# A change to a kernel

A Trainium2 kernel in raw Bass. Each change is traced through the code before it is run; then its result is given, and at the end why.

## The inputs

From the reference program:

~~~python
kernel_name = 'mk_prb_d1_jaxref_r4_4ffff2'
~~~

The reference program's inputs, by name, type and shape:

~~~text
L0_attn_x: float32 [16, 512, 256]
L0_attn_log_lambda: float32 [64]
L0_attn_B_w: float32 [64, 256]
L0_attn_C_w: float32 [256, 64]
L0_attn_D_skip: float32 [256]
L0_attn_ssm_norm_w: float32 [256]
L0_attn_ffn_norm_w: float32 [256]
L0_attn_w1: float32 [688, 256]
L0_attn_w2: float32 [256, 688]
L0_attn_w3: float32 [688, 256]
L0_ffn_gate_w: float32 [32, 256]
L0_ffn_gate_bias: float32 [32]
L0_ffn_w_gate: float32 [32, 128, 256]
L0_ffn_w_up: float32 [32, 128, 256]
L0_ffn_w_down: float32 [32, 256, 128]
L0_ffn_sh_gate: float32 [256, 256]
L0_ffn_sh_up: float32 [256, 256]
L0_ffn_sh_down: float32 [256, 256]
~~~

## The kernel

This version passes the check below. Parts that the changes do not touch are left out, as marked.

~~~python
from contextlib import ExitStack
import concourse.bass as bass
from concourse import mybir
P = 128
F32 = mybir.dt.float32
BF16 = mybir.dt.bfloat16
U32 = mybir.dt.uint32
ALU = mybir.AluOpType
ACT = mybir.ActivationFunctionType
AX_X = mybir.AxisListType.X
ds = bass.ds
D = 256
DC = D // P
N_STATE = 64
D_FF = 688
FT = -(-D_FF // P)
# ... lines 17 to 22 left out
SHARED = 256
# ... lines 24 to 28 left out
GT = 4
G = GT * P
class Steps:
    def __init__(self, eng, sem):
        self.eng, self.sem, self.n = eng, sem, 0
# ... lines 34 to 38 left out
def build(nc, x, log_lambda, BT, CT, D_skip, ssm_w, ssm_w_col, ffn_w_col, w13T, w2T, gateT, gate_bias, wexp,
          shguT, shdT, out):
    T = x.shape[0]
    NT = T // P
    GROUPS = T // G
    HALVES = 2
    HT = NT // HALVES
# ... lines 46 to 57 left out
    CH = FT + SHARED // P
    FULL = (FT - 1) * P
    REST = D_FF - FULL
    UP_AT = 64
    GH = G // 2
    FIRST = HT // GT
    PICKED = float(2 ** 17 + 1)
    GONE = -9e29
    LATE = range(FIRST, GROUPS)
    PIECES = 8
    PIECE = HT // PIECES
    assert GROUPS == 16 and NT == 64 and CH == 8 and ALL % 2 == 0 and FIRST_HALF % 2 == 0
# ... lines 70 to 72 left out
    rinv_rows = nc.dram_tensor("rinv_rows", [NT, P], F32).ap()
# ... lines 74 to 76 left out
    with ExitStack() as ctx:
        def sb(name, shape, dt=F32):
            return ctx.enter_context(nc.sbuf_tensor(name, shape, dt))
        def sem(name):
            return ctx.enter_context(nc.semaphore(name))
# ... lines 82 to 99 left out
        w13 = sb("w13", [P, 2, DC, FULL])
        w13_last = sb("w13_last", [P, DC, UP_AT + REST])
        w2 = sb("w2", [P, FT, D])
        shgu = sb("shgu", [P, 2, DC, SHARED])
        shd = sb("shd", [P, SHARED // P, D])
# ... lines 105 to 111 left out
        loglam = sb("loglam", [2 * N_STATE, 1])
        lam = sb("lam", [2 * N_STATE, 1])
# ... lines 114 to 117 left out
        after = sb("after", [P, P], BF16)
# ... lines 119 to 166 left out
            return te(scores)[:, h * HT:(h + 1) * HT, :]
        ARENA = 9472
        arena = sb("arena", [P, ARENA])
        at[0] = 0
        def take(n):
            at[0] += n
            assert at[0] <= ARENA
            return arena[:, at[0] - n:at[0]]
        xT = take(DC * G).rearrange("p (c n) -> p c n", c=DC)
        bu = take(GH)
        hs = take(G)[:, 0:GH]
        x1 = take(GT * D).rearrange("p (t d) -> p t d", d=D)
        z = take(GT * D).rearrange("p (t d) -> p t d", d=D)
        at_zT = at[0]
        zT = take(DC * G).rearrange("p (c n) -> p c n", c=DC)
        at_h = at[0]
        HR = 3
        h = [take(G) for _ in range(HR)]
        gate = [take(G) for _ in range(2)]
        part_early = [take(GT * D).rearrange("p (t d) -> p t d", d=D) for _ in range(2)]
        assert at[0] == ARENA
# ... lines 188 to 194 stand in the diff
        eg = [take(2 * P).rearrange("p (s n) -> p s n", n=P) for _ in range(2)]
        assert at[0] <= at_zT
        at[0] = at_zT
        ey = [take(2 * D).rearrange("p (s d) -> p s d", d=D) for _ in range(RING)]
        wgu = [take(4 * INNER * 2).rearrange("p (s w) -> p s w", s=2) for _ in range(2)]
        eh = [take(2 * P).rearrange("p (s n) -> p s n", n=P) for _ in range(2)]
        xn_late = big[:, 0:GT * D].rearrange("p (t d) -> p t d", d=D)
        part_late = [big[:, (1 + j) * GT * D:(2 + j) * GT * D].rearrange("p (t d) -> p t d", d=D) for j in range(3)]
        ps = ctx.enter_context(nc.psum_tensor("ps", [P, 8, 512], F32))
        x_loaded = sems("x_loaded", 4)
# ... lines 205 to 210 stand in the diff
        dve_step = sem("dve_step")
        act_step = sem("act_step")
        var_ready = sem("var_ready")
        std_ready = sem("std_ready")
        nmr_ready = sem("nmr_ready")
        a0_xn_dve = sem("a0_xn_dve")
        a0_xn_act = sem("a0_xn_act")
        a0_xposed = sem("a0_xposed")
        a0_xT_ready = sem("a0_xT_ready")
        a0_products_ready = sem("a0_products_ready")
        a0_lT_ready = sem("a0_lT_ready")
        a0_logits_ready = sem("a0_logits_ready")
        logits_kept = sem("logits_kept")
        ms_x_ready = sem("ms_x_ready")
        scores_ready = sem("scores_ready")
        rms_x_ready = sem("rms_x_ready")
        bT_folded = sem("bT_folded")
        skip_folded = sem("skip_folded")
        lam_spread = sem("lam_spread")
        w13_folded = sem("w13_folded")
        lam_ready = sem("lam_ready")
        sel_ready = sem("sel_ready")
        ranks_ready = sem("ranks_ready")
# ... lines 234 to 245 left out
        rinvT_ready = sem("rinvT_ready")
        rinv_stored = sems("rinv_stored", HALVES)
# ... lines 248 to 263 left out
        scattered = [sems(f"scattered{h_}_", PIECES) for h_ in range(HALVES)]
        wexp_loaded = sem("wexp_loaded")
        rows_loaded = sems("rows_loaded", RING)
        rposed = sem("rposed")
        rT_ready = sem("rT_ready")
        wgu_ready = sem("wgu_ready")
        wcol_ready = sem("wcol_ready")
        egu_ready = sem("egu_ready")
        eg_ready = sem("eg_ready")
        eh_ready = sem("eh_ready")
        ey_ready = sem("ey_ready")
        ey_act = sem("ey_act")
        ey_dve = sem("ey_dve")
        ey_stored = sems("ey_stored", RING)
        gathered = sems("gathered", DEEP)
        xT_stored = sem("xT_stored")
        zT_stored = sem("zT_stored")
        part_kept = sem("part_kept")
        xT_reloaded = sem("xT_reloaded")
        zT_reloaded = sem("zT_reloaded")
        part_reloaded = sem("part_reloaded")
        part_loaded = sems("part_loaded", RING)
        summed = sem("summed")
# ... lines 287 to 293 stand in the diff
        WEXP_LOADS = 1 + 1 + PIECES
        def hidden_rows(s):
            return slice(0, P) if s < CH - 1 else slice(UP_AT, UP_AT + REST)
        def state_rows(half):
            return slice(half * N_STATE, (half + 1) * N_STATE)
        def rest_rows(half):
# ... lines 300 to 305 stand in the diff
            if g > FIRST:
                return xn_late
            return rows_of[g // 8][:, g % 8 * GT:(g % 8 + 1) * GT, 0:D]
        def x_of(g):
            return xr[g % 4]
        def part_of(g):
            return part_late[g % 3] if g in LATE else part_early[g % 2]
        def one_expert(n):
            return n < SAME or n >= ALL - LATE_SAME
        def pair_rows(of_tiles, n):
            return of_tiles[n * 2 * P:(n + 1) * 2 * P, :].rearrange("(s p) w -> p s w", p=P)
        def needs_second_half(n):
            return 2 * n + 1 >= OWN
        SUMS = 4
        def sum_after(n):
            return [(j // SUMS, j % SUMS) for j in range(HT * SUMS) if FIRST_HALF // 2 + 6 + j * 15 // 16 == n]
        def summed_after(n):
            return [i for i, j in sum_after(n) if j == SUMS - 1]
        def results_stored(eng, pairs):
            for q in range(RING):
# ... lines 326 to 329 left out
        def store_pads(eng, half):
            lo, hi = ((OWN - 1, FIRST_HALF), (FIRST_HALF, LATE_PAIRS_AT))[half]
            eng.dma_start(sorted_rows[lo * P:hi * P, :].rearrange("(t p) w -> p t w", p=P),
                          pad_row.unsqueeze(1).to_broadcast([P, hi - lo, ROW])).then_inc(padded[half], 16)
        @block.sync
        def _(sp):
            def load_x(n, g):
                sp.dma_start(xr[n % 4], group_rows(x, g)).then_inc(x_loaded[n % 4], 16)
            def load_x_a0(n):
                if n >= 4:
                    sp.wait_ge(a0_xn_dve, min(n - 3, FIRST))
                    sp.wait_ge(a0_xn_act, n - 3)
                load_x(n, n % GROUPS)
            for n in range(6):
                load_x_a0(n)
            for dst, src in ((bT[:, :, :], BT), (ssmw_col[:, :], ssm_w_col),
                             (skip_w[:, :], D_skip.partition_broadcast(P)),
                             (ssmw_row, ssm_w.partition_broadcast(P)),
                             (loglam[state_rows(0), :], log_lambda.rearrange("(n a) -> n a", a=1)),
                             (loglam[state_rows(1), :], log_lambda.rearrange("(n a) -> n a", a=1)),
# ... lines 350 to 377 stand in the diff
                sp.wait_ge(te_ready, 1)
                sp.dma_start(te_dram.rearrange("k (p c) -> p k c", c=TE_C), te_u[:, :, :]).then_inc(te_stored, 16)
                sp.wait_ge(te_stored, 16)
                for k in range(2):
                    sp.dma_start(te_row[:, k * NTILE:(k + 1) * NTILE], te_dram[k:k + 1, 0:NTILE]
                                 ).then_inc(te_loaded, 16)
            def load_wexp(lo, hi):
                sp.dma_start(big[:, lo:hi], wexp[:, lo:hi]).then_inc(wexp_loaded, 16)
            def store_part(g):
                sp.wait_ge(part_ready, g + 1)
                sp.dma_start(group_rows(parts, g), part_of(g)).then_inc(part_stored[g % 2], 16)
            for g in range(FIRST - 1):
                if g + 4 <= FIRST:
                    sp.wait_ge(x_used, g + 1)
                    load_x(g + 4, g + 4)
                store_part(g)
                if g + 2 == FIRST:
                    sp.wait_ge(rinv_stored[1], 16)
                sp.wait_ge(bu_scaled, g + 1)
                load_rinv(g + 2)
                if g == 5:
                    turn_tile_experts()
                    sp.wait_ge(slots_ready, HALVES * SLOT_PIECES)
# ... lines 401 to 467 left out
            for g in LATE:
                for t in range(GT):
                    if g > FIRST:
                        store_out((g - 1) * GT + t)
                    if t == 2 and g + 5 < GROUPS:
                        sp.wait_ge(x_used, g + 2)
                        load_x(g + 5, g + 5)
                    if t == 2 and g + 3 < GROUPS:
                        sp.wait_ge(bu_scaled, g + 2)
                        load_rinv(g + 3)
            for t in range(GT):
                store_out((GROUPS - 1) * GT + t)
# ... lines 480 to 482 left out
        def _(pool):
# ... lines 484 to 487 left out
            nc.gpsimd.memset(w13_last[:, :, REST:UP_AT], 0.0)
# ... lines 489 to 506 left out
            pool.wait_ge(small_loaded, 16 * SMALL)
# ... lines 508 to 510 left out
            nc.gpsimd.tensor_tensor(skip_w[:, :], skip_w[:, :], ssmw_row, ALU.mult).then_inc(skip_folded, 1)
            pool.wait_ge(lam_ready, 1)
            nc.gpsimd.tensor_scalar(lam_b[:, :], lam_b[:, :], lam[:, :], None, ALU.mult).then_inc(lam_spread, 1)
            pool.wait_ge(consts_loaded, 16 * CONSTS)
            for c in range(DC):
                for m in range(2):
                    nc.gpsimd.tensor_scalar(w13[:, m, c, :], w13[:, m, c, :], ffnw_col[:, c:c + 1], None, ALU.mult)
                last = nc.gpsimd.tensor_scalar(w13_last[:, c, :], w13_last[:, c, :], ffnw_col[:, c:c + 1], None, ALU.mult)
            last.then_inc(w13_folded, 1)
            for half in range(HALVES):
                pool.wait_ge(padded[half], 16)
                for t in range(HT):
                    if t % SLOT_PIECE == 0:
                        pool.wait_ge(slots_ready, half * SLOT_PIECES + t // SLOT_PIECE + 1)
# ... lines 525 to 530 left out
            for half in range(HALVES):
# ... lines 532 to 542 left out
        def _(act):
# ... lines 544 to 551 left out
                act.wait_ge(nmr_ready, g + 1)
                for t in range(GT // 2 if g < FIRST else 0, GT):
                    i = g * GT + t
                    last = nc.scalar.activation(xn_a0(g)[:, t, :], xr[g % 4][:, t, :],
                                                ACT.Identity, bias=nmr[:, i:i + 1], scale=rstd[:, i:i + 1])
                last.then_inc(a0_xn_act, 1)
            def xn_a0(g):
                return rows_of[g // 8][:, g % 8 * GT:(g % 8 + 1) * GT, 0:D]
            def a0_copy(g):
                act.wait_ge(a0_xposed, g + 1)
                for c in range(DC):
                    last = nc.scalar.activation(a0_xT[g % 2][:, c, :], ps[:, 2 + 2 * (g % 2) + c, :], ACT.Copy)
                last.then_inc(a0_xT_ready, 1)
            def a0_copy_products(g):
                act.wait_ge(a0_products_ready, g + 1)
                nc.scalar.activation(a0_lT[g % 2], ps[:, 6, 0:P], ACT.Copy).then_inc(a0_lT_ready, 1)
            def a0_rms(half):
                of_half = slice(half * HT, (half + 1) * HT)
                act.wait_ge(ms_x_ready, half + 1)
                nc.scalar.activation(rinv[:, of_half], rinv[:, of_half], ACT.Sqrt, bias=rms_eps[:, :]
                                     ).then_inc(rms_x_ready, 1)
# ... lines 573 to 584 stand in the diff
            def xT_copy(n):
                act.wait_ge(xposed, n + 1)
                for c in range(DC):
                    last = nc.scalar.activation(xT[:, c, :], ps[:, c, :], ACT.Copy)
                last.then_inc(xT_ready, 1)
            def rms_z(n):
                act.wait_ge(x1_ready, n + 1)
                for t in range(GT):
                    last = nc.scalar.activation(z[:, t, :], x1[:, t, :], ACT.Square, accum_out=ssz[:, t:t + 1])
                step.done(last)
                step.wait()
                nc.scalar.activation(ssz[:, :], ssz[:, :], ACT.Sqrt, bias=rms_eps[:, :], scale=1.0 / D
                                     ).then_inc(rms_z_ready, 1)
            def zT_copy(n):
                act.wait_ge(zposed, n + 1)
                for c in range(DC):
                    last = nc.scalar.activation(zT[:, c, :], ps[:, c, :], ACT.Copy)
                last.then_inc(zT_ready, 1)
            def gate_tile(g, s):
                c = CH * g + s
                act.wait_ge(gu_ready, c + 1)
                if c >= 2:
                    act.wait_ge(h_made, c - 1)
                m = P if s < CH - 1 else REST
                nc.scalar.activation(gate[s % 2][hidden_rows(s), :], ps[0:m, 2 + 2 * (s % 2), :], ACT.Silu
                                     ).then_inc(gate_ready, 1)
# ... lines 611 to 619 stand in the diff
            def make_scores(half):
                of_half = slice(half * HW, (half + 1) * HW)
# ... lines 622 to 627 stand in the diff
                    a0_copy(g + 1)
                if 0 <= g + 3 < GROUPS:
# ... lines 630 to 655 stand in the diff
                act.wait_ge(rposed, n + 1)
                nc.scalar.activation(rT[n % 2], ps[:, n % 2, :], ACT.Copy).then_inc(rT_ready, 1)
            def e_gate(n):
                act.wait_ge(egu_ready, n + 1)
                nc.scalar.activation(
                    eg[n % 2], ps[:, 2 + n % 2, 0:2 * P].rearrange("p (s i) -> p s i", s=2), ACT.Silu
                ).then_inc(eg_ready, 1)
            def e_out(n):
                act.wait_ge(wcol_ready, n + 1)
                act.wait_ge(ey_ready, n + 1)
                if n == 0:
                    act.wait_ge(zT_stored, 16)
                if n >= RING:
                    act.wait_ge(ey_stored[n % RING], 16 * (n // RING))
                nc.scalar.activation(ey[n % RING][:, 0, :], ps[:, 4 + 2 * (n % 2), 0:D], ACT.Copy,
                                     scale=wcol[:, n % RING, 0:1]).then_inc(ey_act, 1)
            act.wait_ge(te_loaded, 16 * 2)
            for par in range(2):
                act.wait_ge(part_stored[par], 16 * len(range(par, FIRST, 2)))
            rT_copy(0)
            for n in range(ALL):
# ... lines 677 to 682 left out
            for g in LATE:
                act_group(g, g + 1 < GROUPS)
        @block.vector
        def _(dve):
# ... lines 687 to 700 left out
            def normalise(dst, src, g, tiles):
                for t in range(tiles):
                    i = g * GT + t
                    last = tsc(dst[:, t, :], src[:, t, :], rstd[:, i:i + 1], nmr[:, i:i + 1], ALU.mult, ALU.add)
# ... lines 705 to 724 left out
            def r_pairs(half):
                dve.wait_ge(scores_ready, half + 1)
                dve.wait_ge(small_loaded, 16 * SMALL)
# ... lines 728 to 829 left out
            def r_slot_table(half):
                by_expert, past, past_full = (a.rearrange("p (e t) -> p e t", t=HT) for a in (work, wt, table))
                tt(past, by_expert, cut.unsqueeze(2).to_broadcast([P, E, HT]), ALU.is_ge)
                do(tt(past_full, by_expert, cut_part.unsqueeze(2).to_broadcast([P, E, HT]), ALU.is_ge))
                tt(past, past, apart.unsqueeze(2).to_broadcast([P, E, HT]), ALU.mult)
                do(tt(past_full, past_full, apart_part.unsqueeze(2).to_broadcast([P, E, HT]), ALU.mult))
                do(tt(wt, wt, table, ALU.add))
                do(tt(work, work, wt, ALU.add))
                do(tt(te(slot_t).rearrange("p t e -> p e t"), work.rearrange("p (e t) -> p e t", t=HT),
                      base.unsqueeze(2).to_broadcast([P, E, HT]), ALU.add))
            def r_top_slots(half, j):
                tiles = range(j * SLOT_PIECE, (j + 1) * SLOT_PIECE)
                for t in tiles:
                    last = nc.vector.max(top_slots[:, t * K:(t + 1) * K], te(slot_t)[:, t, :])
                do(last)
                of_piece = slice(j * SLOT_PIECE * K, (j + 1) * SLOT_PIECE * K)
                tsc(slots[:, half * HT:(half + 1) * HT, :].rearrange("p t k -> p (t k)")[:, of_piece],
                    top_slots[:, of_piece], -PICKED, None, ALU.add).then_inc(slots_ready, 1)
# ... lines 848 to 874 left out
                do(tsc(te_from, tile_f, late_tiles, float(NTILE), ALU.add, ALU.is_ge))
                count_ended(te_val, end_late)
                take_from()
                do(tsc(te_f, te_f, float(E - 1), None, ALU.min))
                tsc(te_u[:, 0, :], te_f, float(WEXP), None, ALU.mult)
                do(nc.vector.tensor_copy(te_u[:, 1, :], te_f))
                dve.sem_inc(te_ready, 1)
            def r_choice(half, k):
                if k == 0:
                    r_pairs(half)
                    r_groups()
                elif k == 1:
                    for s in range(1, 5):
                        r_ranks(s)
                elif k == 2:
                    for s in range(5, 8):
                        r_ranks(s)
                    r_mask()
                elif k < 7:
                    r_top8(k - 3)
# ... lines 895 to 906 stand in the diff
                if g == 3 and s == 3:
                    r_weights(1)
                if g == 5 and s == 0:
                    r_slot_table(1)
                elif g == 5 and s == 1:
                    for j in range(SLOT_PIECES):
                        r_top_slots(1, j)
                elif g == 5 and s == 2:
                    r_tile_experts()
            def route_late(g, s):
                if g in (3, 4) and s == 6:
                    r_slots(1, g - 3)
                if g == 4 and s == 7:
                    r_bases(1)
            def a1_norm(g):
                if g > FIRST:
                    dve.wait_ge(x_loaded[g % 4], 16 * ((GROUPS + g) // 4 + 1))
                    normalise(xn_late, x_of(g), g, GT).then_inc(xn_ready, 1)
            def bu_scale(n):
                dve.wait_ge(rinv_loaded[n % 2], 32 * (n // 2 + 1))
                dve.wait_ge(bu_ready, n + 1)
                tt(bu, ps[:, 0, 0:GH], rinv_b[:, n % 2, :], ALU.mult).then_inc(bu_scaled, 1)
            def scan(n):
                dve.wait_ge(bu_scaled, n + 1)
                do(nc.vector.tensor_tensor_scan(hs[state_rows(0), :], lam_b[state_rows(0), :], bu[state_rows(0), :], 0.0,
                                                ALU.mult, ALU.add))
                nc.vector.tensor_copy(carried[state_rows(1), :], hs[state_rows(0), GH - 1:GH]).then_inc(carry_ready, 1)
                dve.wait_ge(carry_ready, n + 1)
                nc.vector.tensor_tensor_scan(hs[state_rows(1), :], lam_b[state_rows(1), :], bu[state_rows(1), :],
                                             carried[state_rows(1), :], ALU.mult, ALU.add).then_inc(hs_ready, 1)
            def make_x1(n):
                for t in range(GT):
                    last = nc.vector.scalar_tensor_tensor(z[:, t, :], xn_of(n)[:, t, :],
                                                          rinv[:, n * GT + t:n * GT + t + 1],
                                                          skip_w[:, :], ALU.mult, ALU.mult)
                do(last)
                do(tt(z, z, xn_of(n), ALU.add))
                dve.wait_ge(y_ready, n + 1)
                for b in range(2):
                    last = tt(x1[:, 2 * b:2 * b + 2, :], z[:, 2 * b:2 * b + 2, :],
                              ps[:, b, :].rearrange("p (t d) -> p t d", d=D), ALU.add)
# ... lines 948 to 953 stand in the diff
            def make_z(n):
                dve.wait_ge(rms_z_ready, n + 1)
                do(nc.vector.reciprocal(rz[:, :], ssz[:, :]))
                for t in range(GT):
                    last = tsc(z[:, t, :], x1[:, t, :], rz[:, t:t + 1], None, ALU.mult)
                last.then_inc(z_ready, 1)
            def h_tile(g, s):
                c = CH * g + s
                at_p = hidden_rows(s)
                up = 3 + 2 * (s % 2) if s < CH - 1 else 2 + 2 * (s % 2)
                dve.wait_ge(gate_ready, c + 1)
                if c >= HR:
                    dve.wait_ge(down_done, c - HR + 1)
                if s < CH - 1:
                    last = tt(h[c % HR], gate[s % 2], ps[:, up, :], ALU.mult)
                else:
                    for half in range(2):
                        last = tt(h[c % HR][rest_rows(half), half_cols(half)], gate[s % 2][at_p, half_cols(half)],
                                  ps[at_p, up, half_cols(half)], ALU.mult)
                last.then_inc(h_made, 1)
# ... lines 974 to 983 left out
            def sum_step(i, j):
# ... lines 985 to 997 left out
                if i // GT < GROUPS - 1:
                    last.then_inc(summed, 1)
                else:
                    do(last)
            def combine(i):
                for j in range(SUMS):
                    sum_step(i, j)
            def finish_tiles():
                tiles = range((GROUPS - 1) * GT, NT)
                for i in tiles:
                    combine(i)
                dve.wait_ge(down_done, CH * GROUPS)
                for t, i in enumerate(tiles):
                    tt(gathered_at[place(i)][:, 0, :], gathered_at[place(i)][:, 0, :],
                       ps[:, 6 + t // 2, t % 2 * D:(t % 2 + 1) * D], ALU.add).then_inc(summed, 1)
            def dve_group(g, more):
                if more:
                    a1_norm(g + 1)
                for s in range(CH):
                    h_tile(g, s)
                    if g < FIRST:
# ... lines 1019 to 1031 stand in the diff
                if g < GROUPS - 1:
                    finish_part(g)
                else:
                    finish_tiles()
            for g in range(-4, GROUPS - 2):
                if g + 2 >= 0:
                    a0_normalise(g + 2)
                if g + 4 < GROUPS:
                    a0_stats(g + 4)
                if g + 2 in (7, 15):
                    a0_mean_square((g + 2) // 8)
                if g + 2 == 8:
                    a0_inverse(0)
                if g in (8, 9, 10, 11):
                    r_choice(0, g - 8)
                if g == 11:
                    bu_scale(0)
                    dve.wait_ge(lam_spread, 1)
                    scan(0)
                if g == 12:
                    r_choice(0, 4)
# ... lines 1053 to 1067 stand in the diff
            experts = [[dve.alloc_register(f"dve_expert{j}_{k}") for k in range(4)] for j in range(3)]
            def load_tables(n):
                dve.load(offsets[n // 2 % 3], te_row[0:1, 2 * n:2 * n + 4])
                dve.load(experts[n // 2 % 3], te_row[0:1, NTILE + 2 * n:NTILE + 2 * n + 4])
            def copy_weights(n):
                if n >= 2:
                    dve.wait_ge(egu_ready, n - 1)
                for s in range(1 if one_expert(n) else 2):
                    at_w = dve.snap(offsets[n // 2 % 3][2 * (n % 2) + s], min_val=0, max_val=(E - 1) * WEXP)
                    last = nc.vector.tensor_copy(wgu[n % 2][:, s, :], big[:, ds(at_w, 4 * INNER)])
                last.then_inc(wgu_ready, 1)
            def e_hidden(n):
                dve.wait_ge(eg_ready, n + 1)
                if n >= 2:
                    dve.wait_ge(ey_ready, n - 1)
                tt(eh[n % 2], eg[n % 2], ps[:, 2 + n % 2, 2 * P:].rearrange("p (s i) -> p s i", s=2),
                   ALU.mult).then_inc(eh_ready, 1)
            def e_out(n):
                dve.wait_ge(wcol_ready, n + 1)
                dve.wait_ge(ey_ready, n + 1)
                if n == 0:
# ... lines 1089 to 1124 left out
            for g in LATE:
                dve_group(g, g + 1 < GROUPS)
        @block.tensor
        def _(pe):
            mm, tp = nc.tensor.matmul, nc.tensor.transpose
            def a0_transpose(g):
                pe.wait_ge(a0_xn_dve, min(g + 1, FIRST))
                pe.wait_ge(a0_xn_act, g + 1)
                src = rows_of[g // 8][:, g % 8 * GT:(g % 8 + 1) * GT, 0:D]
                for c in range(DC):
                    for t in range(GT):
                        last = tp(ps[:, 2 + 2 * (g % 2) + c, t * P:(t + 1) * P], src[:, t, c * P:(c + 1) * P], ident[:, :])
                last.then_inc(a0_xposed, 1)
            def a0_router(g):
                pe.wait_ge(a0_xT_ready, g + 1)
                for c in range(DC):
                    for t in range(GT):
                        last = mm(ps[t * E:(t + 1) * E, 6, 0:P], gT[:, c, :], a0_xT[g % 2][:, c, t * P:(t + 1) * P],
                                  start=c == 0, stop=c == DC - 1, tile_position=(0, t * E))
                last.then_inc(a0_products_ready, 1)
            def a0_logits(g):
# ... lines 1146 to 1151 stand in the diff
                    last = tp(ps[0:HT, 7, 2 * P:3 * P], rinv[:, g // 8 * HT:(g // 8 + 1) * HT], ident[:, :])
                last.then_inc(a0_logits_ready, 1)
            def rank_product(half, b):
                cols = sel.rearrange("p (t e) -> p e t", e=E)[:, b * E // 2:(b + 1) * E // 2, :]
                at_bank = 4 + 2 * b if half == 0 else 0
                mm(ps[:, at_bank, :], ones_bf[:, :], cols, start=True, stop=True)
                mm(ps[:, at_bank + 1, :], after[:, :], cols, start=True, stop=True).then_inc(ranks_ready, 1)
            def transpose_group(src, posed):
                for c in range(DC):
                    for t in range(GT):
                        last = tp(ps[:, c, t * P:(t + 1) * P], src[:, t, c * P:(c + 1) * P], ident[:, :])
                last.then_inc(posed, 1)
            def transpose_x(n):
                if n > FIRST:
                    pe.wait_ge(xn_ready, n - FIRST)
                transpose_group(xn_of(n), xposed)
            def transpose_z(n):
                pe.wait_ge(z_ready, n + 1)
                transpose_group(z, zposed)
            def bu_product(n):
                pe.wait_ge(xT_ready, n + 1)
# ... lines 1173 to 1184 left out
            def gu_product(g, s):
                c0 = CH * g + s
                if c0 >= 2:
                    pe.wait_ge(h_made, c0 - 1)
                if s == CH - 1:
                    for c in range(DC):
                        last = mm(ps[0:UP_AT + REST, 2 + 2 * (s % 2), :], w13_last[:, c, :], zT[:, c, :],
                                  start=c == 0, stop=c == DC - 1)
                else:
                    src = xT if s < 2 else zT
                    w = shgu if s < 2 else w13
                    lo = P * (s if s < 2 else s - 2)
                    for u in range(2):
                        for c in range(DC):
                            last = mm(ps[:, 2 + 2 * (s % 2) + u, :], w[:, u, c, lo:lo + P], src[:, c, :],
                                      start=c == 0, stop=c == DC - 1)
                last.then_inc(gu_ready, 1)
            def down_product(g, s):
                c = CH * g + s
                pe.wait_ge(h_made, c + 1)
                if s == 0:
                    if g > 0:
# ... lines 1207 to 1212 stand in the diff
                    last = mm(ps[:, 6 + t // 2, (t % 2) * D:(t % 2 + 1) * D], h[c % HR][at_p, t * P:(t + 1) * P], w,
                              start=s == 0 and t % 2 == 0, stop=s == CH - 1 and t % 2 == 1, skip_group_check=True)
                last.then_inc(down_done, 1)
            def pe_group(g, more):
                for s in range(CH):
# ... lines 1218 to 1233 stand in the diff
                        pe.wait_ge(x1_ready, g + 2)
                        rank_product(1, g - 3)
                    if s >= 1:
                        down_product(g, s - 1)
                if more:
                    if g in (3, 4):
                        pe.wait_ge(ranks_used, g)
                    transpose_z(g + 1)
                down_product(g, CH - 1)
            pe.wait_ge(consts_made, 1)
            pe.wait_ge(router_loaded, 16)
            a0_transpose(0)
            for g in range(GROUPS):
                if g + 1 < GROUPS:
                    a0_transpose(g + 1)
                if g >= 1:
                    a0_logits(g - 1)
                a0_router(g)
                if g == 9:
                    transpose_x(0)
                if g == 11:
                    pe.wait_ge(bT_folded, 1)
                    bu_product(0)
                if g == 13:
                    pe.wait_ge(small_loaded, 16 * SMALL)
                    y_product(0)
# ... lines 1260 to 1270 stand in the diff
            def load_offsets(n):
                pe.load(regs[n // 2 % 3], te_row[0:1, 2 * n:2 * n + 4])
            def r_transpose(n):
                pe.wait_ge(rows_loaded[n % RING], 16 * (n // RING + 1))
                for s in range(2):
                    for c in range(DC):
                        j = 2 * c + s
                        last = tp(ps[:, n % 2, j * P:(j + 1) * P], rows[n % RING][:, s, c * P:(c + 1) * P], ident[:, :])
                last.then_inc(rposed, 1)
            def e_gu(n):
                pe.wait_ge(rT_ready, n + 1)
                pe.wait_ge(wgu_ready, n + 1)
                of_s = [(0, 2)] if one_expert(n) else [(0, 1), (1, 2)]
                for s, end in of_s:
                    for u in range(2):
                        for c in range(DC):
                            at_w = (2 * c + u) * INNER
                            last = mm(ps[:, 2 + n % 2, (2 * u + s) * P:(2 * u + end) * P],
                                      wgu[n % 2][:, s, at_w:at_w + INNER],
                                      rT[n % 2][:, (2 * c + s) * P:(2 * c + end) * P],
                                      start=c == 0, stop=c == DC - 1)
# ... lines 1292 to 1319 left out
            for g in LATE:
                pe_group(g, g + 1 < GROUPS)
def kernel(**inputs):
# ... lines 1323 to 1331 left out
    arrays = {
# ... lines 1333 to 1340 left out
        "w13T": np.stack([split(a["w1"].T), split(a["w3"].T)], axis=1),
        "w2T": a["w2"].T,
# ... lines 1343 to 1345 left out
        "shguT": np.stack([split(a["f_sh_gate"].T), split(a["f_sh_up"].T)], axis=1),
        "shdT": split(a["f_sh_down"].T),
# ... lines 1348 to 1356 left out
~~~

## The check

Each version is built for the chip and then run in the instruction-level simulator with its race detector on. The run must end, and the outputs must be finite and agree with the reference within bounds. A version can fail by a data race, a semaphore race, a deadlock, NaN or inf, wrong values, a read of memory that it has not written, or a refusal by the build. The simulator fills memory that was never written with NaN and refuses most reads of bytes that still belong to an earlier tile. The race detector takes semaphore waits and drains, with what follows from them, as order. Queue order serves between TensorE's matmuls and transposes, except in the row-tile case below; on another engine it does not order a compute instruction's write after an earlier compute instruction's read, whatever the distance. It also counts as data races, when nothing orders them, two engines on one PSUM bank and 32-partition quadrant, reads included; two matmuls from different row tiles of one tiling mode into one bank and quadrant; and two Pool instructions in which different Q7 cores both read or both write the same 16 partitions, the cores being counted from each operand's start partition. A wait on an engine's compute instruction covers its earlier compute instructions. Most reads of SBUF or PSUM bytes last written under another tensor's name are refused, padding included.

## Change 1, to the kernel above

~~~diff
--- before.py
+++ after.py
@@ -188,7 +188,7 @@
         at[0] = at_h
         a0_xT = [take(DC * G).rearrange("p (c n) -> p c n", c=DC) for _ in range(2)]
         a0_lT = [take(P) for _ in range(2)]
-        rinvT = take(2 * P)[0:HT, :].rearrange("p (h n) -> p h n", n=P)
+        rinvT = arena[0:HT, ARENA - 2 * P:].rearrange("p (h n) -> p h n", n=P)
         at[0] = 0
         rows = [take(2 * ROW).rearrange("p (s w) -> p s w", w=ROW) for _ in range(RING)]
         rT = [take(2 * D) for _ in range(2)]
@@ -205,6 +205,7 @@
         router_loaded = sem("router_loaded")
         small_loaded = sem("small_loaded")
         consts_loaded = sem("consts_loaded")
+        down_loaded = sem("down_loaded")
         consts_made = sem("consts_made")
         routing_consts_made = sem("routing_consts_made")
         pool_step = sem("pool_step")
@@ -287,7 +288,8 @@
         out_stored = sems("out_stored", DEEP)
         block = ctx.enter_context(nc.Block())
         SMALL = 10
-        CONSTS = 9
+        CONSTS = 5
+        DOWNS = 4
         SLOT_PIECES = 4
         SLOT_PIECE = HT // SLOT_PIECES
         assert FIRST == 8
@@ -300,6 +302,8 @@
             return slice(UP_AT, UP_AT + REST) if half == 0 else slice(0, REST)
         def half_cols(half):
             return slice(half * GH, (half + 1) * GH)
+        def lag(g):
+            return 1 if g == 0 else 0
         def group_rows(t, g):
             return t[g * G:(g + 1) * G, :].rearrange("(t p) d -> p t d", p=P)
         def xn_of(g):
@@ -350,28 +354,35 @@
                              (bias_row[:, :], gate_bias.partition_broadcast(P)),
                              (cT[state_rows(0), :], CT), (cT[state_rows(1), :], CT), (ffnw_col[:, :], ffn_w_col)):
                 sp.dma_start(dst, src).then_inc(small_loaded, 16)
-            for n in range(6, 11):
-                load_x_a0(n)
-            for dst, src in ((shgu[:, :, :, :], shguT), (w13[:, 0, :, :], w13T[:, 0, :, 0:FULL]),
-                             (w13[:, 1, :, :], w13T[:, 1, :, 0:FULL]),
-                             (w13_last[:, :, 0:REST], w13T[:, 0, :, FULL:]),
-                             (w13_last[:, :, UP_AT:], w13T[:, 1, :, FULL:]),
-                             (w2[:, 0:FT - 1, :], w2T[0:FULL, :].rearrange("(f p) d -> p f d", p=P)),
-                             (w2[rest_rows(0), FT - 1, :], w2T[FULL:, :]), (w2[rest_rows(1), FT - 1, :], w2T[FULL:, :]),
-                             (shd[:, :, :], shdT)):
-                sp.dma_start(dst, src).then_inc(consts_loaded, 16)
-            for n in range(11, 14):
+            for n in range(6, 14):
                 load_x_a0(n)
             def load_rinv(g):
                 for half in range(2):
                     sp.dma_start(rinv_b[state_rows(half), g % 2, :],
                                  rinv_rows[g * GT + 2 * half:g * GT + 2 * half + 2, :].rearrange("t p -> (t p)")
                                  .partition_broadcast(N_STATE)).then_inc(rinv_loaded[g % 2], 16)
+            def store_rinv(half):
+                sp.wait_ge(rinvT_ready, half + 1)
+                sp.dma_start(rinv_rows[half * HT:(half + 1) * HT, :], rinvT[:, half, :]
+                             ).then_inc(rinv_stored[half], 16)
+            store_rinv(0)
             sp.wait_ge(rinv_stored[0], 16)
             for g in range(2):
                 load_rinv(g)
-            for n in range(14, GROUPS + 4):
+            for dst, src in ((shgu[:, :, :, :], shguT), (w13[:, 0, :, :], w13T[:, 0, :, 0:FULL]),
+                             (w13[:, 1, :, :], w13T[:, 1, :, 0:FULL]),
+                             (w13_last[:, :, 0:REST], w13T[:, 0, :, FULL:]),
+                             (w13_last[:, :, UP_AT:], w13T[:, 1, :, FULL:])):
+                sp.dma_start(dst, src).then_inc(consts_loaded, 16)
+            for n in range(14, GROUPS + 1):
                 load_x_a0(n)
+            for dst, src in ((shd[:, :, :], shdT),
+                             (w2[:, 0:FT - 1, :], w2T[0:FULL, :].rearrange("(f p) d -> p f d", p=P)),
+                             (w2[rest_rows(0), FT - 1, :], w2T[FULL:, :]), (w2[rest_rows(1), FT - 1, :], w2T[FULL:, :])):
+                sp.dma_start(dst, src).then_inc(down_loaded, 16)
+            for n in range(GROUPS + 1, GROUPS + 4):
+                load_x_a0(n)
+            store_rinv(1)
             sp.wait_ge(routing_consts_made, 1)
             store_pads(sp, 1)
             def turn_tile_experts():
@@ -573,12 +584,7 @@
             def a0_keep_rinv(half):
                 act.wait_ge(a0_logits_ready, 8 * (half + 1))
                 nc.scalar.activation(rinvT[:, half, :], ps[0:HT, 7, 2 * P:3 * P], ACT.Copy).then_inc(rinvT_ready, 1)
-                act.wait_ge(rinvT_ready, half + 1)
-                act.dma_start(rinv_rows[half * HT:(half + 1) * HT, :], rinvT[:, half, :]
-                              ).then_inc(rinv_stored[half], 16)
             def a0_keep_logits(g):
-                if g % 8 == 7:
-                    a0_keep_rinv(g // 8)
                 act.wait_ge(a0_logits_ready, g + 1)
                 nc.scalar.activation(logits[:, g * GT * E:(g + 1) * GT * E], ps[:, 7, 0:P], ACT.Copy
                                      ).then_inc(logits_kept, 1)
@@ -611,9 +617,12 @@
             def act_group(g, more):
                 for s in range(CH):
                     gate_tile(g, s)
-                    if more and s == 1:
+                    if g == 0 and s == 1:
+                        rms_z(0)
+                        zT_copy(0)
+                    if more and s == 1 + lag(g):
                         xT_copy(g + 1)
-                    if more and s == 5:
+                    if more and s == 5 + lag(g):
                         rms_z(g + 1)
                 if more:
                     zT_copy(g + 1)
@@ -622,6 +631,12 @@
                 act.wait_ge(logits_kept, (half + 1) * FIRST)
                 nc.scalar.activation(scores[:, of_half], logits[:, of_half], ACT.Sigmoid).then_inc(scores_ready, 1)
             for g in range(-3, GROUPS):
+                if g == FIRST:
+                    a0_keep_logits(g - 1)
+                    make_scores(0)
+                    act.wait_ge(small_loaded, 16 * SMALL)
+                    nc.scalar.activation(lam[:, :], loglam[:, :], ACT.Sigmoid).then_inc(lam_ready, 1)
+                    a0_keep_rinv(0)
                 if 0 <= g + 2 < GROUPS:
                     a0_normalise(g + 2)
                 if 0 <= g + 1 < GROUPS:
@@ -630,26 +645,17 @@
                     a0_std(g + 3)
                 if g >= 0:
                     a0_copy_products(g)
-                if g >= 1:
+                if g >= 1 and g != FIRST:
                     a0_keep_logits(g - 1)
                 if (g + 2) % 8 == 7 and g > 0:
                     a0_rms((g + 2) // 8)
-                if g == 4:
+                if g == 10:
+                    xT_copy(0)
                     act.wait_ge(routing_consts_made, 1)
                     store_pads(act, 0)
-                if g == FIRST:
-                    make_scores(0)
-                    act.wait_ge(small_loaded, 16 * SMALL)
-                    nc.scalar.activation(lam[:, :], loglam[:, :], ACT.Sigmoid).then_inc(lam_ready, 1)
-                if g == 10:
-                    xT_copy(0)
-                if g == 14:
-                    rms_z(0)
             a0_keep_logits(GROUPS - 1)
-            zT_copy(0)
+            a0_keep_rinv(1)
             make_scores(1)
-            for half in range(HALVES):
-                act.wait_ge(rinv_stored[half], 16)
             for g in range(FIRST):
                 act_group(g, True)
             def rT_copy(n):
@@ -895,12 +901,8 @@
                 else:
                     r_select(half)
             def route(g, s):
-                if g == 0 and s == 0:
-                    r_slot_table(0)
-                    r_top_slots(0, 0)
-                elif g == 0 and s == 1:
-                    for j in range(1, SLOT_PIECES):
-                        r_top_slots(0, j)
+                if g == 0 and 2 <= s < 1 + SLOT_PIECES:
+                    r_top_slots(0, s - 1)
                 k = (CH * g + s - 12) // 2
                 if 0 <= k < 8 and s % 2 == 0:
                     r_choice(1, k)
@@ -948,6 +950,9 @@
                 last.then_inc(x1_ready, 1)
                 dve.wait_ge(x1_ready, n + 1)
                 dve.wait_ge(x_loaded[n % 4], 16 * ((GROUPS + n) // 4 + 1))
+                if n == 1:
+                    for half in range(HALVES):
+                        dve.wait_ge(rinv_stored[half], 16)
                 if 2 <= n <= FIRST:
                     dve.wait_ge(part_stored[n % 2], 16 * (n // 2))
                 tt(part_early[n % 2] if n == FIRST else part_of(n), x_of(n), x1, ALU.add).then_inc(x_used, 1)
@@ -1019,13 +1024,15 @@
                         route(g, s)
                     elif s % 2 == 1 and g > FIRST:
                         combine((g - 1) * GT + s // 2)
-                    if more and s == 2:
+                    if g == 0 and s == 1:
+                        make_z(0)
+                    if more and s == 2 + lag(g):
                         bu_scale(g + 1)
-                    if more and s == 3:
+                    if more and s == 3 + lag(g):
                         scan(g + 1)
-                    if more and s == 4:
+                    if more and s == 4 + lag(g):
                         make_x1(g + 1)
-                    if more and s == 6:
+                    if more and s == 6 + lag(g):
                         make_z(g + 1)
                     if g < FIRST:
                         route_late(g, s)
@@ -1053,15 +1060,16 @@
                     r_choice(0, 5)
                 if g == 13:
                     r_choice(0, 6)
-                    dve.wait_ge(skip_folded, 1)
-                    make_x1(0)
             a0_inverse(1)
             r_choice(0, 7)
-            make_z(0)
             r_weights(0)
             for b in range(2):
                 r_slots(0, b)
             r_bases(0)
+            r_slot_table(0)
+            r_top_slots(0, 0)
+            dve.wait_ge(skip_folded, 1)
+            make_x1(0)
             for g in range(FIRST):
                 dve_group(g, True)
             offsets = [[dve.alloc_register(f"dve_offset{j}_{k}") for k in range(4)] for j in range(3)]
@@ -1146,6 +1154,8 @@
                 pe.wait_ge(a0_lT_ready, g + 1)
                 if g >= 1:
                     pe.wait_ge(logits_kept, g)
+                if g == FIRST:
+                    pe.wait_ge(rinvT_ready, 1)
                 last = tp(ps[:, 7, 0:P], a0_lT[g % 2], ident[:, :])
                 if g % 8 == 7:
                     pe.wait_ge(rinv_ready, g // 8 + 1)
@@ -1207,6 +1217,7 @@
                         pe.wait_ge(part_ready, g)
                     else:
                         pe.wait_ge(ranks_used, 2)
+                        pe.wait_ge(down_loaded, 16 * DOWNS)
                 for t in (0, 2, 1, 3):
                     at_p = slice(0, P) if s < CH - 1 else rest_rows(t // 2)
                     w = shd[:, s, :] if s < 2 else w2[at_p, s - 2, :]
@@ -1218,16 +1229,19 @@
                     if g == 0 and s == 1:
                         pe.wait_ge(ranks_used, 1)
                     if s == 2:
+                        if g == 0:
+                            transpose_z(0)
+                            pe.wait_ge(w13_folded, 1)
                         pe.wait_ge(zT_ready, g + 1)
                         if g == FIRST:
                             pe.wait_ge(zT_reloaded, 16)
                     gu_product(g, s)
-                    if more and s == 1:
+                    if more and s == 1 + lag(g):
                         pe.wait_ge(zT_ready, g + 1)
                         transpose_x(g + 1)
-                    if more and s == 2:
+                    if more and s == 2 + lag(g):
                         bu_product(g + 1)
-                    if more and s == 4:
+                    if more and s == 4 + lag(g):
                         y_product(g + 1)
                     if g in (3, 4) and s == 6:
                         pe.wait_ge(sel_ready, 2)
@@ -1260,11 +1274,10 @@
             a0_logits(GROUPS - 1)
             pe.wait_ge(sel_ready, 1)
             pe.wait_ge(logits_kept, GROUPS)
+            pe.wait_ge(rinvT_ready, HALVES)
             rank_product(0, 0)
             rank_product(0, 1)
-            transpose_z(0)
             pe.wait_ge(consts_loaded, 16 * CONSTS)
-            pe.wait_ge(w13_folded, 1)
             for g in range(FIRST):
                 pe_group(g, True)
             regs = [[pe.alloc_register(f"offset{j}_{k}") for k in range(4)] for j in range(3)]
~~~

### Trace

**Step 1. The hunks, in order.**
- `rinvT` moves to the last 2P arena columns.
- A new semaphore `down_loaded` appears; CONSTS goes 9 to 5, DOWNS = 4.
- `lag(g)` is 1 for group 0 only.
- SP: x loads, `store_rinv`, gate/up weights and down weights are reordered; the rinv store leaves ACT's queue.
- ACT: `a0_keep_rinv` is separated from `a0_keep_logits`; the group 8 block moves earlier; `store_pads(act, 0)` moves to g == 10; `rms_z(0)` and `zT_copy(0)` move into group 0; the final `rinv_stored` waits go.
- DVE: `r_slot_table(0)` and `r_top_slots(0, 0)` precede group 0, pieces 1..3 go to s = 2..4; `make_x1(0)` and `make_z(0)` move later; `make_x1(1)` gains `rinv_stored` waits.
- PE: `rinvT_ready` waits, a `down_loaded` wait, `transpose_z(0)` and the `w13_folded` wait moved to g = 0, s = 2, with `lag` on three stages.

**Step 2. What does the new rinvT overlay?** Arena columns: xT 0–1024, bu to 1280, hs to 1792, x1 to 2816, z to 3840, zT to 4864, h to 6400, gate to 7424, part_early[0] to 8448, part_early[1] to 9472. a0_xT is 4864–6912, a0_lT 6912–7168. The old rinvT was 7168–7424, inside gate[1], which explains ACT's removed final waits. The new one is 9216–9472, the tail of part_early[1]. Its first overwriter is `make_x1(1)`, since `part_of(1)` is part_early[1] and group 0 uses [0]. Before that write stand `if n == 1: for half in range(HALVES): dve.wait_ge(rinv_stored[half], 16)`. ACT's writes precede the stores through `rinvT_ready`. All views belong to tensor `arena`. Group 0 does not overwrite an rinvT in flight.

**Step 3. Counts on the weight loads.** `consts_loaded`: shgu, two w13, two w13_last, five DMAs, 80 = 16 * CONSTS. `down_loaded`: shd, w2 main, two w2 rests, four, 64 = 16 * DOWNS. Of these loads Pool folds only w13 and w13_last, both in the first set. PE's first use of shd is `down_product(0, 0)`, after `ranks_used` 2 and `down_loaded` 64. w2 is first used at s = 2. The memset columns REST:UP_AT (48:64) stay disjoint from both w13_last loads.

**Step 4. Can SP's new order starve the first phase?** `load_x_a0(13)` needs a0_xn_act 10, reached when ACT finishes `a0_normalise(9)` at its g = 7. `store_rinv(0)` then needs rinvT_ready 1, from `a0_keep_rinv(0)` at the top of ACT g = 8. That needs a0_logits_ready 8: PE iteration 8 runs `a0_transpose(9)` (xn_act 10, already met), then `a0_logits(7)`, needing a0_lT_ready 8 (ACT g = 7) and rinv_ready 1 (DVE `a0_inverse(0)` at its g = 6, fed by `a0_rms(0)` at ACT g = 5). DVE at g = 6 needs only x load 10. No link asks for x loads 14 and up. Load 19 needs xn_act 16, ACT g = 13; `store_rinv(1)` needs ACT's loop tail, which asks nothing of later SP work.

**Step 5. ACT at g == 8.** Keep logits 7, scores, lam, then rinv. `make_scores(0)` needs logits_kept 8, just produced. DVE's iteration 8 `r_choice(0, 0)` waits on scores_ready, which comes earlier than before. `g != FIRST` prevents a second keep. At g == 10 `xT_copy(0)` needs PE iteration 9's transpose, which needs nothing from this iteration. `store_pads(act, 0)` waits for Pool constants; the `padded[0]` wait seen on Pool comes after its folds. Pool's intervening left-out lines cannot be judged.

**Step 6. Bank 7.** `a0_keep_rinv` now reads bank 7 after logits_kept is raised, so is logits_kept still enough before PE overwrites? Not alone. For a0_logits(8) the added `pe.wait_ge(rinvT_ready, 1)` supplies the order; before the rank products, which write banks 4 to 7, `rinvT_ready, HALVES` does. Between keeps 7 and 15 no other rinv read occurs.

**Step 7. Banks 0 and 1 with a late make_x1(0).** `y_product(0)` fills them at PE g = 13; they must survive until DVE reads after `r_top_slots(0, 0)`. In between PE writes 4–5 and 6, 7 for a0, 4–7 for ranks, 2–3 for gu(0,0), 4–5 for gu(0,1) after ranks_used 1. The next writer of 0 and 1 is `transpose_z(0)` at s = 2, behind z_ready 1, later on DVE than make_x1(0). Safe. make_x1(0) also needs x_loaded[0] = 80, load 16, inside `range(14, GROUPS + 1)`.

**Step 8. Group 0 as a queue trip.** PE: gu(0,0), gu(0,1), down(0,0), then transpose_z(0). DVE: h(0,0), h(0,1), make_z(0). ACT: gate(0,0), gate(0,1), rms_z(0) (x1_ready 1 already), zT_copy(0). z_ready, zposed and zT_ready follow in that order, and gu(0,2) reads the new zT. `w13_folded` is awaited before the first w13 use, since s < 2 uses shgu.
Then PE transpose_x(1) at s = 2, ACT xT_copy(1) after gate(0,2), PE bu(1) at s = 3, DVE bu_scale at 3, scan at 4, PE y at 5, DVE make_x1 at 5, ACT rms_z at 6, DVE make_z at 7, PE transpose_z(1) after the loop. h(0,3) needs down_done 1 (PE s = 1), h(0,5) needs 3 (PE s = 3), h(0,7) needs 5 (PE s = 5, after y(1), which needs scan at s = 4). Each wait points backwards, so no cycle appears.

**Step 9. Reuse of z, x1, xT, hs.** Does DVE's make_x1(1) write z while PE still reads it? h(0,2) waited gate_ready 3, which ACT raises after zT_copy(0), hence after zposed 1. The same chain covers make_z(0)'s earlier DVE reads of x1 and the x_used instruction's read, since z_ready covers earlier DVE work. xT_copy(1) follows xposed 2, behind gu(0,1)'s reads on PE. hs is rewritten after y_ready 1, awaited in make_x1(0). Later groups have lag 0, the old schedule.

**Step 10. Routing pieces.** `2 <= s < 5` gives j = 1, 2, 3; with piece 0 outside, slots_ready still reaches 4 for half 0. Round two starts at CH*g + s = 12, so nothing printed touches slot_t earlier; its allocation is left out. r_slot_table(0) follows r_bases(0). SP's `rinv_stored[1]` wait at g = 6 still precedes load_rinv(8).

**Step 11. Weighing.** No fault was found. The riskiest new access is ACT's rinvT write and SP's DMA read under part_early[1], closed by `dve.wait_ge(rinv_stored[half], 16)` in make_x1(1); next comes the bank 7 read, closed by the `rinvT_ready` waits. The forecast is that this version passes, with residual doubt in the left-out Pool and DVE lines.

Verdict before the run: it passes the check (chance of passing: 85 in 100).

### Result

The version passed the check.

## Why change 1 passed

A near version failed with a data race:

~~~text
PsumBankConflict: PSUM bank conflict (core 0): PE WRITE(ps) and the earlier Activation READ(ps) both use PSUM bank 7, partitions 0-31, and nothing orders them: the earlier instruction is Activation instruction #138 and engine PE is only synchronized with Activation instructions through #137.
Prior Instruction I-5520 : ACT Activation wait:S[a0_logits_ready]>=16 out=[dt.float32@arena_set+9344:[[9472, 32], [1, 128]]] in=[dt.float32@ps_set+3840:[[4096, 32], [1, 128]], 0, 1, 0] func=ActivationFunctionType.Copy  update:S[rinvT_ready]++1
[cut]
~~~

From that version to this one:

~~~diff
--- before.py
+++ after.py
@@ -1275,4 +1275,5 @@
             pe.wait_ge(sel_ready, 1)
             pe.wait_ge(logits_kept, GROUPS)
+            pe.wait_ge(rinvT_ready, HALVES)
             rank_product(0, 0)
             rank_product(0, 1)
~~~

The likeliest break is PSUM bank 7. The change takes `a0_keep_rinv` out of `a0_keep_logits`, where it ran before the logits copy. There, `logits_kept` also covered the rinv copy, because a wait on an engine's compute instruction covers its earlier compute instructions. Now `a0_keep_rinv(1)` follows `a0_keep_logits(GROUPS - 1)`, so `pe.wait_ge(logits_kept, GROUPS)` stops one ACT instruction short of the copy that reads `ps[0:HT, 7, 2 * P:3 * P]`.

`rank_product(0, 1)` writes banks 6 and 7 (`at_bank = 4 + 2 * b`, and the next). The added `pe.wait_ge(rinvT_ready, HALVES)` orders it after both rinv copies. Half 0 has its own wait before `a0_logits(8)` writes bank 7.

The near version lacks only that one line. Its message names the ACT copy waiting on `a0_logits_ready` >= 16, with output at 9344 = 9216 + 128 (`rinvT` half 1) and input at 3840 = 7 * 512 + 256. PE is synchronized only through Activation #137 and the copy is #138. The PE instruction is not named in the printed part; likely it is `rank_product(0, 1)`.

The deciding rule is in the check and the message: two engines on one bank and quadrant need an order, reads included. The PSUM page of the Trainium skill says that such an overlap raises `PSUM_COLLISION` on trn2.

The trace in hindsight. The forecast was right. Step 6 decided it: it asked whether `logits_kept` was "still enough", found that it was not, and named the `rinvT_ready` waits for both halves. The near version's run confirms this for half 1; no run shown lacks the half 0 wait. Recounted: `rinvT` at 9216 to 9472, the x_loaded[0] value 80, DMA totals 80 and 64, and h(0,7) needing down_done 5. Step 11 ranks the `part_early[1]` overlay first and bank 7 second; the near version shows the break at bank 7, while no run of a version without the `rinv_stored` waits in `make_x1` is shown. Steps 5 and 10 leave Pool lines and the allocation of `slot_t` open; the pass settles these for the simulator.

To carry over. When a PSUM read moves behind the instruction whose semaphore the bank's next writer waits on, check that the writer is still ordered after the moved read, for instance by a wait on that read's own increment or on a later compute instruction of its engine, once for each use of that bank.
